# Two-layer graph attention over sparse neighbour lists, with a dense fallback

A Trainium2 kernel in raw Bass, and a series of changes to it. Each change is traced through the code, then its result is given.

The kernel handles 8192 nodes as 64 tiles of 128 rows. In the first pass ScalarE turns adjacency quarters into a mask, TensorE packs it, and VectorE decodes it into neighbour indices, six ordinary slots per row and three shared overflow chunks per tile. SP loads each tile's own rows and Pool gathers the neighbours from `table0` into a four-slot ring `Gt`; VectorE scores, maximises and sums them, ScalarE takes the exponentials, and the result is normalised, staged and stored to `table1`. A second pass gathers from `table1` with the kept indices and adds the query, key and value projections, while a flag sends inputs that do not fit to a dense branch. Engines run fixed per-tile lags and are ordered against each other by counted semaphores.

## The inputs

The reference program's inputs, by name, type and shape:

~~~text
x: float32 [8192, 128]
adj: int32 [8192, 8192]
L0_gnn_W: float32 [128, 128]
L0_gnn_a: float32 [256, 1]
L1_gnn_Wq: float32 [128, 128]
L1_gnn_bq: float32 [128]
L1_gnn_Wk: float32 [128, 128]
L1_gnn_bk: float32 [128]
L1_gnn_Wv: float32 [128, 128]
L1_gnn_bv: float32 [128]
~~~

## The kernel

This version passes the check below. Parts that the changes do not touch are left out, as marked.

~~~python
from contextlib import ExitStack
import concourse.bass as bass
from concourse import mybir
P = 128
F32 = mybir.dt.float32
F16 = mybir.dt.float16
BF16 = mybir.dt.bfloat16
I32 = mybir.dt.int32
U32 = mybir.dt.uint32
U16 = mybir.dt.uint16
ALU = mybir.AluOpType
ACT = mybir.ActivationFunctionType
AX = mybir.AxisListType
NEG = -9000000000000000.0
ALPHA = 0.2
EPS = 1e-05
SEGS = 16
PLACE = 64
PARTS = 8
WORDS = 8 * PARTS
DEPTH = 3
ROUND = 1.5 * 2 ** 29
SLOTS = 24
REGULAR = 6
OVER = SLOTS - REGULAR
OWN = 1 + REGULAR
CHUNKS = 3
ROWS = OWN + CHUNKS
QCOLS = CHUNKS * 128
GROUP = 4
QUARTERS = 4
WIDTH = 132
LISTED = 129
DEALT = 155
def two_layer_graph_attention(nc, x, adj, W, a, Wq, bq, Wk, bk, Wv, bv, out):
    N, D = x.shape
    assert D == P and N == SEGS * 512
    T = N // P
    G = T // GROUP
    SCALE = float(D) ** -0.5
    DE = D + 1
    QUARTER = N // QUARTERS
    x_tiles = x.rearrange("(t p) d -> p t d", p=P)
    out_tiles = out.rearrange("(t p) d -> p t d", p=P)
    col = lambda v: v.rearrange("(p o) -> p o", o=1)
    table0 = nc.dram_tensor("table0", [N + 1, WIDTH], F32, kind="Internal").ap()
    table1 = nc.dram_tensor("table1", [N + 1, D], F32, kind="Internal").ap()
    with ExitStack() as ctx:
        ARENA = 53000
        arena = ctx.enter_context(nc.sbuf_tensor("arena", [P, ARENA], F32))
        psum = ctx.enter_context(nc.psum_tensor("psum", [P, 8, 512], F32))
        sem = lambda name: ctx.enter_context(nc.semaphore(name))
        top = [0]
        def place(shape, dt=F32):
            count = 1
            for n in shape:
                count *= n
            words = -(-count * (2 if dt in (BF16, F16, U16) else 4) // 4)
            words += words % 2
            v = arena[:, top[0]:top[0] + words]
            top[0] += words
            assert top[0] <= ARENA, top
            if dt != F32:
                v = v.bitcast(dt)
            v = v[:, 0:count]
            names = "abcd"[:len(shape)]
            if len(shape) > 1:
                v = v.rearrange(f"p ({' '.join(names)}) -> p {' '.join(names)}",
                                **{k: n for k, n in zip(names, shape)})
            return v
        X = place([T, D])
# ... lines 72 to 92 left out
        idx_all = place([T, ROWS - 1], U32)
        slot_all = place([T, CHUNKS])
        pad_all = place([T, 1 + SLOTS], BF16)
        iota_q = place([CHUNKS])
        iota_over = place([OVER])
        iota_odd = place([QCOLS], F16)
        mine = place([GROUP, QCOLS])
        dist = place([2, QCOLS], F16)
        hot = place([GROUP, CHUNKS, OVER])
        owned_list = place([GROUP, CHUNKS, DEALT])
        owned = owned_list[:, :, :, 0:P]
        early = top[0]
        Gt = place([GROUP, ROWS, WIDTH])
        weighted = place([CHUNKS, P])
        acc_sb = place([2, WIDTH])
        l10 = place([2, ROWS])
        slot_e = place([2, CHUNKS, OVER])
        S = place([2, 1 + SLOTS])
        neg_max = place([2, 1])
# ... lines 112 to 208 left out
        V = [bank(0), bank(1)]
# ... lines 210 to 343 left out
        WCH = 512
        WCHUNKS = N // WCH
        PER_QUARTER = max(QUARTER // WCH, 1)
        WTILES = WCH // P
# ... lines 348 to 350 left out
        PICK, LATE, DONE = 3, 6, 7
        PAIRS = T // 2
        UNITS = T // 2
        def live(t, lag):
            return not isinstance(t, int) or 0 <= t - lag < T
        def at_least(eng, what, n):
            if not isinstance(n, int) or n > 0:
                eng.wait_ge(what, n)
        def unrolled(body, end):
            for g in range(end):
                body(g)
        def bodies(eng, body, lo, hi, end):
            for g in range(lo):
                body(g)
            with eng.Fori(lo, hi) as g:
                body(g)
            for g in range(hi, end):
                body(g)
# ... lines 369 to 379 left out
        def _(sp):
# ... lines 381 to 393 left out
            def load_self(v, k):
                sp.dma_start(Gt[:, k, 0, :], table0[bass.ds(v * P + 1, P), :]).then_inc(self_in[k], 16)
            def load_group(g):
                for b in range(GROUP):
# ... lines 398 to 401 left out
                            load_adj(s + 2, b % 2, q)
                    if isinstance(s, int) and s == 5:
                        sp.wait_ge(zeros_in, 32)
                        for k in range(4):
                            sp.wait_ge(table0_in[k], 16 * UNITS // 4)
                        load_self(0, 0)
                    if not isinstance(s, int) or 5 <= s < T + 4:
                        at_least(sp, summed, s - 7)
                        load_self(s - 4, b)
                    if b == 2 and (not isinstance(g, int) or 0 <= g - 3 < G):
                        sp.wait_ge(stage_done, (g - 2) * GROUP)
                        sp.dma_start(table1[1:N + 1, :].rearrange("(t p) d -> p t d", p=P)
                                     [:, bass.ds((g - 3) * GROUP, GROUP), :], stage[:, :, :]).then_inc(table1_in, 16)
            bodies(sp, load_group, 4, 15, 19)
            sp.wait_ge(flag_done, 1)
            whole = sp.value_load(flag[0:1, 0:1], min_val=0, max_val=1)
            with sp.If(whole > 0):
                sp.wait_ge(x_done, T)
                sp.wait_ge(stage_done, T)
                sp.wait_ge(table1_in, 16 * G)
                sp.dma_start(X[:, :, :], x_tiles).then_inc(w_x_again, 16)
                for layer in range(2):
                    def load_whole(t, first):
# ... lines 425 to 435 left out
            with sp.Else():
                sp.wait_ge(table1_in, 16 * G)
                def write_out(g):
                    sp.wait_ge(x_done, T + (g + 1) * GROUP)
                    sp.dma_start(out_tiles[:, bass.ds(g * GROUP, GROUP), :], X[:, bass.ds(g * GROUP, GROUP), :])\
                      .then_inc(out_written, 16)
                def own_rows(g):
                    for b in range(GROUP):
                        t = g * GROUP + b
                        sp.wait_ge(summed, T + t - 3)
                        sp.dma_start(Gt[:, b, 0, 0:D], table1[bass.ds(t * P + 1, P), :]).then_inc(self_in[b], 16)
                    if not isinstance(g, int) or g >= 2:
                        write_out(g - 2)
# ... lines 449 to 453 left out
        def _(pool):
# ... lines 455 to 467 left out
            nc.gpsimd.memset(wh_rows[:, :, :, :], 1.0).then_inc(pool_consts, 1)
            nc.gpsimd.memset(Gt[:, GROUP - 1, ROWS - 1, :], 0.0).then_inc(pool_consts, 1)
            nc.gpsimd.iota(iota_over[:, :], pattern=[[1, OVER]], base=0, **small).then_inc(pool_consts, 1)
            nc.gpsimd.iota(part_c[:, :], pattern=[[PLACE, PARTS], [0, 8]], base=0, **small).then_inc(pool_consts, 1)
            nc.gpsimd.iota(scratch_p, pattern=[[0, PARTS], [1, PLACE]], base=0, **small).then_inc(pool_consts, 1)
            nc.gpsimd.iota(scratch_q, pattern=[[1, QCOLS]], base=0, **small).then_inc(pool_consts, 1)
            nc.gpsimd.iota(iota_q[:, :], pattern=[[P, CHUNKS]], base=0, channel_multiplier=1,
                           allow_small_or_imprecise_dtypes=True).then_inc(pool_consts, 1)
            pool.wait_ge(pool_consts, 15)
            pool.dma_start(table0[0:1, :], zeros).then_inc(zeros_in, 16)
            pool.dma_start(table1[0:1, :], zeros[:, 0:D]).then_inc(zeros_in, 16)
            for i in range(UNITS):
                pool.wait_ge(wh_kept, i + 1)
                pool.dma_start(table0[1 + 2 * P * i:1 + 2 * P * (i + 1), :].rearrange("(t p) d -> p t d", p=P),
                               wh_rows[:, i % 4, :, :]).then_inc(table0_in[i % 4], 16)
            for k in range(4):
                pool.wait_ge(table0_in[k], 16 * UNITS // 4)
            pool.wait_ge(zeros_in, 32)
            for v in range(T):
                if v >= GROUP:
                    pool.wait_ge(summed, v - 3)
                pool.wait_ge(idx_done, v + 1)
                for c in range(ROWS - 1):
                    pool.indirect_dma_start(Gt[:, v % GROUP, c + 1, :], None, table0,
                                            bass.IndirectOffsetOnAxis(idx_all[:, v, c:c + 1], 0))\
                        .then_inc(rows_in[v % GROUP], 16)
            pool.wait_ge(flag_done, 1)
            whole = pool.value_load(flag[0:1, 0:1], min_val=0, max_val=1)
            with pool.If(whole > 0):
                for layer in range(2):
                    with pool.Fori(0, WCHUNKS) as i:
                        pool.wait_ge(w_h_done, (i + 1) * WTILES + layer * T)
                        nc.gpsimd.tensor_copy(wH[:, bass.ds(i * WTILES, WTILES), :], wstage[:, :, :]).then_inc(w_h_kept, 1)
                    pool.wait_ge(w_ht_done, (layer + 1) * WCHUNKS)
                    def copy_rows(i, first):
                        if layer or not first:
                            pool.wait_ge(w_u_done, i + layer * T)
                        nc.gpsimd.tensor_copy(wrows[:, :], wHT[:, bass.ds(i * P, P)]).then_inc(w_rows_done, 1)
                    counted(pool, T, copy_rows)
            with pool.Else():
                pool.wait_ge(summed, T)
                nc.gpsimd.memset(Gt[:, :, :, D:DE], 1.0).then_inc(ones_in_rows, 1)
                pool.wait_ge(ones_in_rows, 1)
                pool.wait_ge(table1_in, 16 * G)
                for t in range(T):
                    pool.wait_ge(summed, T + t - 3)
                    for c in range(ROWS - 1):
                        pool.indirect_dma_start(Gt[:, t % GROUP, c + 1, 0:D], None, table1,
                                                bass.IndirectOffsetOnAxis(idx_all[:, t, c:c + 1], 0))\
                            .then_inc(rows_in[t % GROUP], 16)
        @block.vector
        def _(dve):
            dve.wait_ge(consts_in, 16 * 9)
            dve.wait_ge(pool_consts, 15)
            nc.vector.tensor_scalar(spread[:, 0, :], ones[:, 0:D], bq_c, None, ALU.mult).then_inc(spread_done, 1)
            nc.vector.tensor_scalar(spread[:, 1, :], ones[:, 0:D], a2_c, None, ALU.mult).then_inc(spread_done, 1)
            nc.vector.tensor_copy(wk_bk[:, 0:D], wk_sb).then_inc(spread_done, 1)
            nc.vector.tensor_copy(wk_bk[:, D:DE], bk_c).then_inc(spread_done, 1)
            nc.vector.tensor_copy(ident16[:, :], ident[:, :]).then_inc(dve_consts, 1)
            nc.vector.tensor_copy(upto[:, :], hT[:, 0, 0:P]).then_inc(dve_consts, 1)
# ... lines 528 to 532 left out
            for k in range(GROUP):
                nc.vector.tensor_copy(dealt[:, k, 0:P], ident[:, :]).then_inc(dve_consts, 1)
            for s in range(SEGS):
                nc.vector.tensor_scalar(shifted[:, s, :], ident[:, :], float(PLACE * 2 ** s), None, ALU.mult)\
                  .then_inc(dve_consts, 1)
            DVE_CONSTS = 9 + SEGS
            dve.wait_ge(diag_in, 16)
            nc.vector.tensor_scalar(neg_diag[:, :], diag[:, :], 0.0, -1.0, ALU.max, ALU.mult).then_inc(dve_consts, 1)
            nc.vector.tensor_scalar(self_s1[:, :, 0], diag[:, :], 0.0, None, ALU.is_gt).then_inc(dve_consts, 1)
            dve.wait_ge(dve_consts, DVE_CONSTS + 2)
# ... lines 543 to 591 left out
            def keep_rows(i):
                ps = bank(4 + i % 2)[:, 0:2 * (D + 2)].rearrange("p (n d) -> p n d", n=2)
                dve.wait_ge(wh_done, i + 1)
                nc.vector.tensor_copy(self_s1[:, 2 * i:2 * i + 2, 1], ps[:, :, D + 1]).then_inc(s1_kept, 1)
                at_least(dve, table0_in[i % 4], 16 * (i // 4))
                nc.vector.tensor_copy(wh_rows[:, i % 4, :, 0:D + 2], ps).then_inc(wh_kept, 1)
# ... lines 598 to 603 left out
            DECODE = 11
            def decode(pair, k, tile):
                step = [0]
                def done(ins):
                    ins.then_inc(decoded, 1)
                    step[0] += 1
                def after(n):
                    dve.wait_ge(decoded, DECODE * pair + n)
# ... lines 612 to 644 left out
            def list_tile(tile, pair):
                k, to = tile % 2, dealt[:, tile % GROUP, LISTED:LISTED + SLOTS]
                dve.wait_ge(decoded, DECODE * (pair + 1))
                nc.vector.max(cand[:, k, WORDS:WORDS + 8], second[:, :, k, :]).then_inc(second_done, 1)
                dve.wait_ge(second_done, tile + 1)
                now = cand[:, k, :]
                for n in range(SLOTS // 8):
                    nc.vector.max(to[:, 8 * n:8 * n + 8], now).then_inc(list_top, 1)
                    if n + 1 < SLOTS // 8:
                        dve.wait_ge(list_top, SLOTS // 8 * tile + n + 1)
                        nc.vector.match_replace(cand2[:, n, :], to[:, 8 * n:8 * n + 8], now, -200000.0).then_inc(list_rest, 1)
                        dve.wait_ge(list_rest, (SLOTS // 8 - 1) * tile + n + 1)
                        now = cand2[:, n, :]
            def count(tile, r, pair):
                at = bass.ds(tile, 2)
                dve.wait_ge(list_top, SLOTS // 8 * (tile + 2))
                nc.vector.tensor_scalar(is_listed[:, :, :], dealt[:, r:r + 2, LISTED:LISTED + SLOTS], 0.0, None, ALU.is_gt)\
                  .then_inc(count_done, 1)
                dve.wait_ge(count_done, 4 * pair + 1)
                nc.vector.tensor_reduce(count_all[:, at], is_listed[:, :, :], AX.X, ALU.add).then_inc(count_done, 1)
                dve.wait_ge(count_done, 4 * pair + 2)
                nc.vector.tensor_scalar(over16[:, :], count_all[:, at], -float(REGULAR), 0.0, ALU.add, ALU.max)\
                  .then_inc(count_done, 1)
                nc.vector.tensor_scalar(len_all[:, at], count_all[:, at], -float(REGULAR), 0.0, ALU.add, ALU.max)\
                  .then_inc(count_done, 1)
                nc.vector.tensor_copy(dealt[:, r:r + 2, P:DEALT:DEALT - 1 - P], self_s1[:, at, :]).then_inc(count_kept, 1)
            def split(tile, r, pair):
                at = bass.ds(tile, 2)
                dve.wait_ge(ends_done, pair + 1)
                nc.vector.tensor_tensor(dealt[:, r:r + 2, LISTED + SLOTS], ends_ps, over16[:, :], ALU.subtract).then_inc(split_done, 1)
                nc.vector.scalar_tensor_tensor(out=mid_all[:, at], in0=ends_ps, scalar=-2.0, in1=over16[:, :],
                                               op0=ALU.mult, op1=ALU.add).then_inc(split_done, 1)
                nc.vector.tensor_scalar(end_all[:, at], ends_ps, 1.0, None, ALU.mult).then_inc(split_done, 1)
            def mark(v, b):
                dve.wait_ge(dist_done, v + 1)
                nc.vector.tensor_scalar(mine[:, b, :], dist[:, b % 2, :], len_all[:, v:v + 1], None, ALU.is_lt)\
                  .then_inc(mine_done, 1)
            PICK_STEPS = 5
            def pick(v, b):
                ps = owned_list[:, b, :, :]
                at = bass.ds(v, 1)
                cut = lambda w: w.rearrange("p o (c k) -> p (o c) k", k=1)
                def after(n):
                    dve.wait_ge(pick_done, PICK_STEPS * v + n)
                over = LISTED + REGULAR
                dve.wait_ge(owned_done, v + 1)
                nc.vector.tensor_tensor(slot_all[:, at, :], one(iota_q), one(ps[:, :, LISTED + SLOTS]), ALU.subtract)\
                  .then_inc(pick_done, 1)
                nc.vector.tensor_scalar(pad_all[:, at, :], one(dealt[:, b, P:LISTED + SLOTS]), 0.0, NEG, ALU.is_le, ALU.mult)\
                  .then_inc(pick_done, 1)
                after(1)
                nc.vector.tensor_tensor(hot[:, b, :, :], one(iota_over).to_broadcast([P, CHUNKS, OVER]),
                                        cut(slot_all[:, at, :]).to_broadcast([P, CHUNKS, OVER]), ALU.is_equal)\
                  .then_inc(pick_done, 1)
                after(3)
                nc.vector.tensor_tensor(picked[:, :, :], hot[:, b, :, :], ps[:, :, over:LISTED + SLOTS], ALU.mult)\
                  .then_inc(pick_done, 1)
                after(4)
                nc.vector.tensor_reduce(dealt[:, b, over:over + CHUNKS], picked[:, :, :], AX.X, ALU.add).then_inc(pick_done, 1)
                after(5)
                nc.vector.tensor_scalar(idx_all[:, v, :], dealt[:, b, LISTED:over + CHUNKS], 0.0, float(N), ALU.max, ALU.min)\
                  .then_inc(idx_done, 1)
            cut_k = lambda w, k: w.rearrange("p (c o) -> p c o", o=1).to_broadcast([P, w.shape[1], k])
            def spread_scores(tt, k, r):
                dve.wait_ge(score_done, tt + 1)
                nc.vector.tensor_tensor(slot_e[:, k, :, :], hot[:, r, :, :], cut_k(l10[:, k, OWN:ROWS], OVER), ALU.mult)\
                  .then_inc(slot_e_done, 1)
            def score0(u, k, r, n):
                dve.wait_ge(rows_in[r], 16 * (ROWS - 1) * n)
                dve.wait_ge(self_in[r], 16 * n)
                nc.vector.tensor_scalar(e10[:, 0:OWN], Gt[:, r, 0:OWN, D], self_s1[:, u, 1:2], None, ALU.add).then_inc(e_done, 1)
                nc.vector.tensor_tensor(e10[:, OWN:ROWS], Gt[:, r, OWN:ROWS, D], owned_list[:, r, :, DEALT - 1], ALU.add)\
                  .then_inc(e_done, 1)
                dve.wait_ge(e_done, 2 * u + 2)
                nc.vector.scalar_tensor_tensor(out=l10[:, k, :], in0=e10[:, :], scalar=ALPHA, in1=e10[:, :],
                                               op0=ALU.mult, op1=ALU.max).then_inc(score_done, 1)
                spread_scores(u, k, r)
            def maxima(tt, k):
                nc.vector.tensor_tensor(S[:, k, 0:OWN], l10[:, k, 0:OWN], pad_all[:, tt % T, 0:OWN], ALU.add).then_inc(s_done, 1)
                dve.wait_ge(scattered, tt + 1)
                nc.vector.tensor_tensor(S[:, k, OWN:], by_slot_ps[k], pad_all[:, tt % T, OWN:], ALU.add).then_inc(s_done, 1)
                dve.wait_ge(s_done, 2 * tt + 2)
                nc.vector.tensor_reduce(neg_max[:, k, :], S[:, k, :], AX.X, ALU.max, negate=True).then_inc(max_done, 1)
            def below(tt, k):
                dve.wait_ge(max_spread, tt + 1)
                nc.vector.tensor_tensor(gap[:, k, :], l10[:, k, OWN:ROWS], max_ps[k], ALU.add).then_inc(gap_done, 1)
            def weigh(tt, k, r):
                dve.wait_ge(p_done, 2 * tt + 2)
# ... lines 733 to 735 left out
            def add_slot(tt, k, r, c, width):
                if c:
                    dve.wait_ge(chained, OWN * tt + c)
                    nc.vector.scalar_tensor_tensor(out=acc_sb[:, k, 0:width], in0=Gt[:, r, c, 0:width], scalar=p10[:, k, c:c + 1],
                                                   in1=acc_sb[:, k, 0:width], op0=ALU.mult, op1=ALU.add).then_inc(chained, 1)
                else:
                    nc.vector.tensor_scalar(acc_sb[:, k, 0:width], Gt[:, r, 0, 0:width], p10[:, k, 0:1], None, ALU.mult)\
                      .then_inc(chained, 1)
            def total(tt, k, width):
                dve.wait_ge(acc_done, tt + 1)
                dve.wait_ge(chained, OWN * (tt + 1))
                nc.vector.tensor_tensor(acc_sb[:, k, 0:width], acc_ps[k][:, 0:width], acc_sb[:, k, 0:width], ALU.add)\
                  .then_inc(summed, 1)
                dve.wait_ge(summed, tt + 1)
                nc.vector.reciprocal(rinv[:, k, :], acc_sb[:, k, width - 1:width]).then_inc(rinv_done, 1)
            def finish(w, tt, k):
                at = bass.ds(w, 1)
                at_least(dve, x_done, tt - 1)
                dve.wait_ge(post_done, tt + 1)
                nc.vector.scalar_tensor_tensor(out=y[:, k, :], in0=zexp[:, k, :], scalar=1.0, in1=pos[:, k, :],
                                               op0=ALU.min, op1=ALU.add).then_inc(y_done, 1)
                dve.wait_ge(y_done, tt + 1)
                nc.vector.scalar_tensor_tensor(out=X[:, at, :], in0=y[:, k:k + 1, :], scalar=-1.0, in1=X[:, at, :],
                                               op0=ALU.add, op1=ALU.add).then_inc(x_done, 1)
            def measure(w, b):
                dve.wait_ge(x_done, w + 1)
                nc.vector.bn_stats(stats[:, b, :], X[:, bass.ds(w, 1), :]).then_inc(stats_done, 1)
            def moments(g):
                def after(n):
                    dve.wait_ge(moment1, 9 * g + n)
# ... lines 766 to 776 left out
                def after(n):
                    dve.wait_ge(moment1, 9 * g + n)
# ... lines 779 to 791 left out
            def survey(g):
                for b in range(GROUP):
# ... lines 794 to 813 left out
                    if live(t, DONE):
                        total(w, w % 2, D + 3)
                    if t < 3:
                        for i in range(12 * t, min(12 * t + 12, UNITS)):
                            keep_turned(i)
                            if i:
                                keep_rows(i - 1)
                        if t == 2:
                            keep_rows(UNITS - 1)
                    if live(t, PICK):
                        pick(v, v % GROUP)
                    if live(t, 1):
                        pair = (t - 1) // 2
                        if b % 2:
                            decode(pair, pair % 2, t - 1)
                        list_tile(t - 1, pair)
                        if b % 2 == 0:
                            count(t - 2, (t - 2) % GROUP, pair)
                    if live(t, DONE):
                        finish(w, w, w % 2)
                        measure(w, w % GROUP)
                    if live(t, LATE):
                        below(u, u % 2)
                    if b == 3 and 0 <= g - 2 < G:
                        polish(g - 2)
                    if b == 2 and 0 <= g - 2 < G:
                        moments(g - 2)
                    if t == T + 3:
# ... lines 842 to 845 left out
            def judge():
                dve.wait_ge(mask_done, QUARTERS * T)
                dve.wait_ge(split_done, 3 * PAIRS)
                nc.vector.tensor_reduce(sums[:, :], sum_all[:, :, :], AX.X, ALU.add).then_inc(bad_done, 1)
                nc.vector.tensor_tensor(counts[:, :], count_all[:, :], self_s1[:, :, 0], ALU.add).then_inc(bad_done, 1)
                nc.vector.tensor_scalar(is_over[:, :], end_all[:, :], float(QCOLS), None, ALU.is_gt).then_inc(bad_done, 1)
                dve.wait_ge(bad_done, 2)
                nc.vector.tensor_tensor(sums[:, :], sums[:, :], counts[:, :], ALU.not_equal).then_inc(bad_done, 1)
                nc.vector.tensor_scalar(is_bare[:, :], counts[:, :], 1.0, None, ALU.is_lt).then_inc(bad_done, 1)
                dve.wait_ge(bad_done, 5)
                nc.vector.tensor_reduce(bad[:, 0:1], sums[:, :], AX.X, ALU.max).then_inc(bad_done, 1)
                nc.vector.tensor_reduce(bad[:, 1:2], is_over[:, :], AX.X, ALU.max).then_inc(bad_done, 1)
                nc.vector.tensor_reduce(bad[:, 2:3], is_bare[:, :], AX.X, ALU.max).then_inc(bad_done, 1)
                dve.wait_ge(bad_done, 8)
                nc.vector.tensor_reduce(bad_row[:, :], bad[:, :], AX.X, ALU.max).then_inc(bad_done, 1)
            unrolled(survey, 19)
            dve.wait_ge(flag_done, 1)
            whole = dve.value_load(flag[0:1, 0:1], min_val=0, max_val=1)
            with dve.If(whole > 0):
# ... lines 865 to 885 left out
                for layer in range(2):
# ... lines 887 to 895 left out
                    with dve.Fori(0, T) as i:
# ... lines 897 to 900 left out
                        for q in range(QUARTERS):
# ... lines 902 to 915 left out
                            nc.vector.tensor_tensor_reduce(out=piece, in0=piece, in1=penalty[:, :], scale=1.0,
                                                           scalar=-3.0e38, op0=ALU.add, op1=ALU.max,
                                                           accum_out=wpmax[:, q:q + 1]).then_inc(w_masked, 1)
                        dve.wait_ge(w_masked, QUARTERS * t + QUARTERS)
                        nc.vector.tensor_reduce(wnmax[:, :], wpmax[:, :], AX.X, ALU.max).then_inc(w_pmax_done, 1)
                        dve.wait_ge(w_pmax_done, t + 1)
                        nc.vector.tensor_scalar(wnmax[:, :], wnmax[:, :], -1.0, None, ALU.mult).then_inc(w_nmax_done, 1)
# ... lines 923 to 930 left out
                        dve.wait_ge(w_z_done, t + 1)
                        nc.vector.tensor_scalar(wzneg[:, :], wz[:, :], 0.0, None, ALU.min).then_inc(w_zneg_done, 1)
                        nc.vector.tensor_scalar(wzpos[:, :], wz[:, :], 0.0, -1.0, ALU.max, ALU.add).then_inc(w_zpos_done, 1)
                        dve.wait_ge(w_zexp_done, t + 1)
                        dve.wait_ge(w_zpos_done, t + 1)
                        nc.vector.tensor_tensor(wzpos[:, :], wzpos[:, :], wzexp[:, :], ALU.add).then_inc(w_y_done, 1)
                        dve.wait_ge(w_y_done, t + 1)
                        nc.vector.tensor_tensor(X[:, bass.ds(i, 1), :], X[:, bass.ds(i, 1), :],
                                                wzpos.rearrange("p (o d) -> p o d", o=1), ALU.add).then_inc(w_x_done, 1)
            with dve.Else():
                def prepare(t, b):
                    at = bass.ds(t, 1)
                    nc.vector.tensor_tensor(hot[:, b, :, :], one(iota_over).to_broadcast([P, CHUNKS, OVER]),
                                            slot_all[:, at, :].rearrange("p o (c k) -> p (o c) k", k=1)
                                            .to_broadcast([P, CHUNKS, OVER]), ALU.is_equal).then_inc(hot_done, 1)
                    dve.wait_ge(dist_done, T + t + 1)
                    nc.vector.tensor_scalar(mine[:, b, :], dist[:, b % 2, :], len_all[:, at], None, ALU.is_lt)\
                      .then_inc(mine_done, 1)
                def keep_u(t, b):
                    dve.wait_ge(u_done, t + 1)
                    nc.vector.scalar_tensor_tensor(out=u_row[:, b, P:], in0=u_ps, scalar=SCALE, in1=scaled_bias[:, :],
                                                   op0=ALU.mult, op1=ALU.add).then_inc(u_kept, 1)
                def score1(u, b, k, n):
                    dve.wait_ge(rows_in[b], 16 * (ROWS - 1) * n)
                    dve.wait_ge(self_in[b], 16 * n)
                    dve.wait_ge(own_done, u + 1)
                    for c in range(CHUNKS):
                        ins = nc.vector.tensor_tensor_reduce(out=prod[:, OWN + c, :], in0=Gt[:, b, OWN + c, 0:DE],
                                                             in1=uq_ps[k][:, c, :], scale=1.0, scalar=0.0, op0=ALU.mult,
                                                             op1=ALU.add, accum_out=l10[:, k, OWN + c:OWN + c + 1])
                    ins.then_inc(score_done, 1)
                    spread_scores(T + u, k, b)
                    for c in range(OWN):
                        ins = nc.vector.tensor_tensor_reduce(out=prod[:, c, :], in0=Gt[:, b, c, 0:DE], in1=u_row[:, b, P:],
                                                             scale=1.0, scalar=0.0, op0=ALU.mult, op1=ALU.add,
                                                             accum_out=l10[:, k, c:c + 1])
                    ins.then_inc(e_done, 1)
                def attend(g):
                    for b in range(GROUP):
                        t = g * GROUP + b
                        r, k = (b - 2) % GROUP, b % 2
                        back, m = (b - 3) % GROUP, (b - 3) % 2
                        if live(t, 1):
                            keep_u(t - 1, (b - 1) % GROUP)
                        if live(t, 2):
                            score1(t - 2, r, k, G + g + (b - 2) // GROUP + 1)
                        if live(t, 3):
                            dve.wait_ge(p_done, 2 * (T + t - 3) + 1)
                            for c in range(OWN):
                                add_slot(T + t - 3, m, back, c, DE)
                        if live(t, 2):
                            dve.wait_ge(e_done, 2 * T + t - 1)
                            maxima(T + t - 2, k)
                        if live(t, 3):
                            total(T + t - 3, m, DE)
                        if live(t, 0):
                            prepare(t, b)
                        if live(t, 2):
                            below(T + t - 2, k)
                        if live(t, 4):
                            finish(t - 4, T + t - 4, k)
                nc.vector.tensor_scalar(scaled_bias[:, :], mix_bias[:, 1, :], SCALE, None, ALU.mult).then_inc(dve_consts, 1)
                dve.wait_ge(dve_consts, DVE_CONSTS + 3)
                unrolled(attend, G + 1)
        @block.scalar
        def _(act):
            flat = adj.rearrange("n m -> (n m)")
            act.dma_start(diag[:, :], flat[0:N * N:N + 1].rearrange("(t p) -> p t", p=P),
                          allow_slow_non_contiguous=True).then_inc(diag_in, 16)
            act.preload_act_table_set("natural_log_exp_and_others")
            act.wait_ge(pool_consts, 15)
            def read_quarter(tile, k, q, nth):
                act.wait_ge(adj_in[k][q], 16 * nth)
                nc.scalar.activation(mask[:, k, q * QUARTER:(q + 1) * QUARTER], adj_sb[:, k, q, :], ACT.Relu,
                                     accum_out=sum_all[:, bass.ds(tile, 1), q:q + 1].rearrange("p o c -> p (o c)"))\
                  .then_inc(mask_done, 1)
            def start_rows(i):
                at_least(act, h_turned, i - 1)
                for n in range(2):
                    m = 2 * i + n
                    nc.scalar.activation(h_rows[:, i % 2, n, :], X[:, m, :], ACT.Relu, bias=shift[:, m:m + 1],
                                         scale=rstd[:, m:m + 1]).then_inc(h_done, 1)
            def measure_spans(t):
                nc.scalar.activation(dist[:, t % 2, :], iota_odd[:, :], ACT.Abs, bias=mid_all[:, t:t + 1]).then_inc(dist_done, 1)
# ... lines 1015 to 1018 left out
            act.wait_ge(root0_done, 1)
            nc.scalar.activation(sd[:, :], sd[:, :], ACT.Exp, scale=-0.5).then_inc(root0_done, 1)
            read_quarter(1, 1, 0, 1)
            act.wait_ge(shift0_done, 1)
            def post(tt, k, src):
                act.wait_ge(rinv_done, tt + 1)
                nc.scalar.activation(pos[:, k, :], src, ACT.Relu, scale=rinv[:, k, :])
                nc.scalar.activation(zexp[:, k, :], src, ACT.Exp, scale=rinv[:, k, :]).then_inc(post_done, 1)
            def prob_rows(tt, k):
                act.wait_ge(max_done, tt + 1)
                nc.scalar.activation(p10[:, k, 0:OWN], S[:, k, 0:OWN], ACT.Exp, bias=neg_max[:, k, :]).then_inc(p_done, 1)
            def prob_over(tt, k):
                act.wait_ge(gap_done, tt + 1)
                nc.scalar.activation(p10[:, k, OWN:ROWS], gap[:, k, :], ACT.Exp).then_inc(p_done, 1)
            def survey(g):
                for b in range(GROUP):
                    t = g * GROUP + b
                    u, v, w = t - LATE, t - PICK, t - DONE
                    def quarter(q):
                        m = t + 2 if q == 0 else t + 1
                        if m < T:
                            if q == 0:
                                act.wait_ge(packed, m - 1)
                            read_quarter(m, m % 2, q, m // 2 + 1)
                    if live(t, DONE):
                        prob_over(w, w % 2)
                    if live(t, PICK):
                        act.wait_ge(split_done, 3 * (v // 2 + 1))
                        at_least(act, mine_done, v - 1)
                        measure_spans(v)
                    quarter(1)
                    quarter(2)
                    if live(t, PICK):
                        act.wait_ge(deal_done, v + 1)
                        nc.scalar.activation(owned_list[:, v % GROUP, :, :], deal_ps[v % 2], ACT.Identity).then_inc(owned_done, 1)
                    if live(t, LATE):
                        prob_rows(u, u % 2)
                    if live(t, DONE):
                        post(w, w % 2, acc_sb[:, w % 2, 0:D])
                    quarter(3)
                    if t < 3:
                        for i in range(12 * t, min(12 * t + 12, UNITS)):
                            start_rows(i)
                    if b == 3 and 0 <= g - 2 < G:
                        act.wait_ge(moment1, 9 * (g - 2) + 5)
                        nc.scalar.activation(m_root[:, :], m_var[:, :], ACT.Ln, bias=eps[:, 0:1]).then_inc(root_done, 1)
                        act.wait_ge(root_done, 2 * (g - 2) + 1)
                        nc.scalar.activation(m_root[:, :], m_root[:, :], ACT.Exp, scale=-0.5).then_inc(root_done, 1)
                    if b < 2 and 0 <= g - 3 < G:
                        if b == 0:
                            act.wait_ge(shift_done, g - 2)
                            at_least(act, table1_in, 16 * (g - 3))
                        for n in (2 * b, 2 * b + 1):
                            nc.scalar.activation(stage[:, n:n + 1, :], X[:, bass.ds((g - 3) * GROUP + n, 1), :], ACT.Relu,
                                                 bias=m_shift[:, n:n + 1], scale=m_rstd[:, n:n + 1]).then_inc(stage_done, 1)
                    quarter(0)
            unrolled(survey, 19)
            act.wait_ge(flag_done, 1)
            whole = act.value_load(flag[0:1, 0:1], min_val=0, max_val=1)
            with act.If(whole > 0):
                def rows_h(m, to, signal):
                    nc.scalar.activation(to, X[:, bass.ds(m, 1), :], ACT.Relu, bias=shift_w[:, bass.ds(m, 1)],
                                         scale=rstd_w[:, bass.ds(m, 1)]).then_inc(signal, 1)
                for layer in range(2):
                    base = layer * T
# ... lines 1084 to 1126 left out
                def attend(g):
                    for b in range(GROUP):
                        t = g * GROUP + b
                        k = b % 2
                        if live(t, -1):
                            if t >= 1:
                                act.wait_ge(mine_done, T + t)
                            measure_spans(t + 1)
                        if live(t, 4):
                            act.wait_ge(rinv_done, T + t - 3)
                            nc.scalar.activation(accn[:, k, :], acc_sb[:, k, 0:D], ACT.Identity, scale=rinv[:, k, :])\
                              .then_inc(accn_done, 1)
                        if live(t, 1):
                            act.wait_ge(own_done, t)
                            nc.scalar.activation(owned[:, (b - 1) % GROUP, :, :], own_ps[(b - 1) % 2], ACT.Identity)\
                              .then_inc(owned_done, 1)
                        if live(t, 0):
                            act.wait_ge(h_col_done, t + 1)
                            nc.scalar.activation(h_col[:, b % 2, :], h_col_ps, ACT.Identity).then_inc(h_col_sb, 1)
                        if live(t, 4):
                            act.wait_ge(acc_turned, t - 3)
                            nc.scalar.activation(accT[:, k, :], accT_ps[k], ACT.Identity).then_inc(accT_done, 1)
                        if live(t, 2):
                            prob_rows(T + t - 2, k)
                        if live(t, 4):
                            act.wait_ge(o_done, t - 3)
                            nc.scalar.activation(pos[:, k, :], o_ps[k], ACT.Relu)
                            nc.scalar.activation(zexp[:, k, :], o_ps[k], ACT.Exp).then_inc(post_done, 1)
                        if live(t, 2):
                            prob_over(T + t - 2, k)
                            weigh_owners(T + t - 2, k, (b - 2) % GROUP)
# ... lines 1158 to 1311 left out
                def attend(g):
                    for b in range(GROUP):
                        t = g * GROUP + b
                        r, k = (b - 2) % GROUP, b % 2
                        if live(t, 3):
                            at_least(pe, post_done, T + t - 4)
                            sum_up(T + t - 3, (b - 3) % 2, (b - 3) % GROUP, DE)
                        if live(t, 4):
                            pe.wait_ge(accn_done, t - 3)
                            nc.tensor.transpose(accT_ps[k], accn[:, k, :], ident[:, :]).then_inc(acc_turned, 1)
                        if live(t, 1):
                            j, m = (b - 1) % GROUP, (b - 1) % 2
                            pe.wait_ge(mine_done, T + t)
                            pe.wait_ge(u_kept, t)
                            for c in range(CHUNKS):
                                mine_c = mine[:, j, c * P:(c + 1) * P]
                                nc.tensor.matmul(own_ps[m][:, c, :], mine_c, ident[:, :], start=True, stop=True)
                                last = nc.tensor.matmul(uq_ps[m][:, c, :], mine_c, u_row[:, j, P:], start=True, stop=True)
                            last.then_inc(own_done, 1)
                        if live(t, 0):
                            pe.wait_ge(self_in[b], 16 * (G + g + 1))
                            at_least(pe, u_kept, t)
                            nc.tensor.transpose(h_col_ps, Gt[:, b, 0, 0:D], ident[:, :]).then_inc(h_col_done, 1)
                        if live(t, 2):
                            scatter(T + t - 2, k, r)
                        if live(t, 4):
                            pe.wait_ge(accT_done, t - 3)
                            nc.tensor.matmul(o_ps[k], accT[:, k, :], proj[:, 1, :], start=True, stop=False)
                            nc.tensor.matmul(o_ps[k], ones[0:1, 0:P], bvrow[0:1, :], start=False, stop=True).then_inc(o_done, 1)
                        if live(t, 0):
                            pe.wait_ge(h_col_sb, t + 1)
                            nc.tensor.matmul(u_ps, h_col[:, b % 2, :], mix[:, 1, :], start=True, stop=True).then_inc(u_done, 1)
                        if live(t, 2):
                            spread_max(T + t - 2, k, r)
                unrolled(attend, G + 1)
_INS = ['x', 'adj', 'L0_gnn_W', 'L0_gnn_a', 'L1_gnn_Wq', 'L1_gnn_bq', 'L1_gnn_Wk', 'L1_gnn_bk', 'L1_gnn_Wv', 'L1_gnn_bv']
_OUTS = [((8192, 128), 'float32')]
def kernel(**inputs):
# ... lines 1350 to 1355 left out
    for name in _INS:
        a = _np.ascontiguousarray(inputs[name])
        arrays[f"in_{name}_dram"] = a
        args.append(nc.dram_tensor(f"in_{name}_dram", a.shape, _mybir.dt.from_np(a.dtype), kind="ExternalInput").ap())
    for i, (shape, dtype) in enumerate(_OUTS):
        dt = _mybir.dt.from_np(_np.dtype(dtype))
        args.append(nc.dram_tensor(f"out_{i}_dram", shape, dt, kind="ExternalOutput").ap())
# ... lines 1363 to 1366 left out
~~~

## The check

Each version is built for the chip and then run in the instruction-level simulator with its race detector on. The run must end, and the outputs must be finite and agree with the reference within bounds. A version can fail by a data race (a PSUM bank conflict among them), a semaphore race, a deadlock, NaN or inf, wrong values, a read of memory that it has not written, or a refusal by the build. The simulator fills memory that was never written with NaN and refuses most reads of bytes that still belong to an earlier tile.

## Change 1, to the kernel above

~~~diff
--- before.py
+++ after.py
@@ -99,6 +99,7 @@
         mine = place([GROUP, QCOLS])
         dist = place([2, QCOLS], F16)
         hot = place([GROUP, CHUNKS, OVER])
+        idx_now = place([GROUP, ROWS - 1], U32)
         owned_list = place([GROUP, CHUNKS, DEALT])
         owned = owned_list[:, :, :, 0:P]
         early = top[0]
@@ -489,7 +490,7 @@
                 pool.wait_ge(idx_done, v + 1)
                 for c in range(ROWS - 1):
                     pool.indirect_dma_start(Gt[:, v % GROUP, c + 1, :], None, table0,
-                                            bass.IndirectOffsetOnAxis(idx_all[:, v, c:c + 1], 0))\
+                                            bass.IndirectOffsetOnAxis(idx_now[:, v % GROUP, c:c + 1], 0))\
                         .then_inc(rows_in[v % GROUP], 16)
             pool.wait_ge(flag_done, 1)
             whole = pool.value_load(flag[0:1, 0:1], min_val=0, max_val=1)
@@ -511,9 +512,10 @@
                 pool.wait_ge(table1_in, 16 * G)
                 for t in range(T):
                     pool.wait_ge(summed, T + t - 3)
+                    pool.wait_ge(idx_done, T + t + 1)
                     for c in range(ROWS - 1):
                         pool.indirect_dma_start(Gt[:, t % GROUP, c + 1, 0:D], None, table1,
-                                                bass.IndirectOffsetOnAxis(idx_all[:, t, c:c + 1], 0))\
+                                                bass.IndirectOffsetOnAxis(idx_now[:, t % GROUP, c:c + 1], 0))\
                             .then_inc(rows_in[t % GROUP], 16)
         @block.vector
         def _(dve):
@@ -679,7 +681,7 @@
                 dve.wait_ge(dist_done, v + 1)
                 nc.vector.tensor_scalar(mine[:, b, :], dist[:, b % 2, :], len_all[:, v:v + 1], None, ALU.is_lt)\
                   .then_inc(mine_done, 1)
-            PICK_STEPS = 5
+            PICK_STEPS = 6
             def pick(v, b):
                 ps = owned_list[:, b, :, :]
                 at = bass.ds(v, 1)
@@ -702,8 +704,10 @@
                 after(4)
                 nc.vector.tensor_reduce(dealt[:, b, over:over + CHUNKS], picked[:, :, :], AX.X, ALU.add).then_inc(pick_done, 1)
                 after(5)
-                nc.vector.tensor_scalar(idx_all[:, v, :], dealt[:, b, LISTED:over + CHUNKS], 0.0, float(N), ALU.max, ALU.min)\
+                nc.vector.tensor_scalar(idx_now[:, b, :], dealt[:, b, LISTED:over + CHUNKS], 0.0, float(N), ALU.max, ALU.min)\
                   .then_inc(idx_done, 1)
+                dve.wait_ge(idx_done, v + 1)
+                nc.vector.tensor_copy(idx_all[:, at, :], idx_now[:, b:b + 1, :]).then_inc(pick_done, 1)
             cut_k = lambda w, k: w.rearrange("p (c o) -> p c o", o=1).to_broadcast([P, w.shape[1], k])
             def spread_scores(tt, k, r):
                 dve.wait_ge(score_done, tt + 1)
@@ -820,8 +824,6 @@
                                 keep_rows(i - 1)
                         if t == 2:
                             keep_rows(UNITS - 1)
-                    if live(t, PICK):
-                        pick(v, v % GROUP)
                     if live(t, 1):
                         pair = (t - 1) // 2
                         if b % 2:
@@ -829,6 +831,8 @@
                         list_tile(t - 1, pair)
                         if b % 2 == 0:
                             count(t - 2, (t - 2) % GROUP, pair)
+                    if live(t, PICK):
+                        pick(v, v % GROUP)
                     if live(t, DONE):
                         finish(w, w, w % 2)
                         measure(w, w % GROUP)
@@ -938,6 +942,8 @@
                         nc.vector.tensor_tensor(X[:, bass.ds(i, 1), :], X[:, bass.ds(i, 1), :],
                                                 wzpos.rearrange("p (o d) -> p o d", o=1), ALU.add).then_inc(w_x_done, 1)
             with dve.Else():
+                def publish(t, b):
+                    nc.vector.tensor_copy(idx_now[:, b:b + 1, :], idx_all[:, bass.ds(t, 1), :]).then_inc(idx_done, 1)
                 def prepare(t, b):
                     at = bass.ds(t, 1)
                     nc.vector.tensor_tensor(hot[:, b, :, :], one(iota_over).to_broadcast([P, CHUNKS, OVER]),
@@ -970,6 +976,8 @@
                         t = g * GROUP + b
                         r, k = (b - 2) % GROUP, b % 2
                         back, m = (b - 3) % GROUP, (b - 3) % 2
+                        if live(t, -1):
+                            publish(t + 1, (b + 1) % GROUP)
                         if live(t, 1):
                             keep_u(t - 1, (b - 1) % GROUP)
                         if live(t, 2):
@@ -991,6 +999,7 @@
                             finish(t - 4, T + t - 4, k)
                 nc.vector.tensor_scalar(scaled_bias[:, :], mix_bias[:, 1, :], SCALE, None, ALU.mult).then_inc(dve_consts, 1)
                 dve.wait_ge(dve_consts, DVE_CONSTS + 3)
+                publish(0, 0)
                 unrolled(attend, G + 1)
         @block.scalar
         def _(act):
~~~

The change gathers rows through a new ring `idx_now` of `GROUP` slots, which `pick` fills and copies to `idx_all` and `publish` refills in the second layer, and it runs `pick` after `count`. Two things are to be checked: whether each `idx_now` slot is rewritten only after the gathers reading it have ended, and whether every wait on `idx_done` and `pick_done` names the count its write reaches.

`pick(v, b)` writes `idx_now[:, b, :]` with `b` equal to v % 4, so it replaces tile v-4. It runs at step v+3, below `total(w, w % 2, D + 3)` with w = v-4. That total sums rows scored by `score0`, which held VectorE at `rows_in[r], 16 * (ROWS - 1) * n`, so the nine gathers had ended. In the second layer `publish(t + 1, ...)` replaces tile t-3, whose `score1` awaited `rows_in` one step earlier; tiles 0 to 3 replace first-layer tiles 60 to 63, which VectorE has already summed in `survey`.

`idx_done` rises once per `pick`, to v+1, then once per `publish` for tiles 0 to 63, to T+t+1; Pool awaits those numbers. `pick_done` rises six times per tile, matching `PICK_STEPS = 6`, and the copy to `idx_all` awaits `idx_done, v + 1`. `publish` reads `idx_all` behind `dve_consts, DVE_CONSTS + 3`, raised by an instruction issued after all 64 copies; the Trainium skill's page "PSUM — Partial Sum Buffer" calls VectorE's queue strict FIFO.

At step t `list_tile` and `count` write `dealt` slots (t-1) % 4 and (t-2) % 4, while `pick` uses (t-3) % 4. The new order touches disjoint slots.

Verdict: it passes the check.

Result: the version passed the check.

## Change 2, on top of change 1

~~~diff
--- before.py
+++ after.py
@@ -409,11 +409,11 @@
                     if not isinstance(s, int) or 5 <= s < T + 4:
                         at_least(sp, summed, s - 7)
                         load_self(s - 4, b)
-                    if b == 2 and (not isinstance(g, int) or 0 <= g - 3 < G):
-                        sp.wait_ge(stage_done, (g - 2) * GROUP)
+                    if b == 0 and (not isinstance(g, int) or 0 <= g - 4 < G):
+                        sp.wait_ge(stage_done, (g - 3) * GROUP)
                         sp.dma_start(table1[1:N + 1, :].rearrange("(t p) d -> p t d", p=P)
-                                     [:, bass.ds((g - 3) * GROUP, GROUP), :], stage[:, :, :]).then_inc(table1_in, 16)
-            bodies(sp, load_group, 4, 15, 19)
+                                     [:, bass.ds((g - 4) * GROUP, GROUP), :], stage[:, :, :]).then_inc(table1_in, 16)
+            bodies(sp, load_group, 4, 15, 20)
             sp.wait_ge(flag_done, 1)
             whole = sp.value_load(flag[0:1, 0:1], min_val=0, max_val=1)
             with sp.If(whole > 0):
@@ -956,21 +956,22 @@
                     dve.wait_ge(u_done, t + 1)
                     nc.vector.scalar_tensor_tensor(out=u_row[:, b, P:], in0=u_ps, scalar=SCALE, in1=scaled_bias[:, :],
                                                    op0=ALU.mult, op1=ALU.add).then_inc(u_kept, 1)
+                PRODUCTS = (OWN + 1) // 2 + CHUNKS
                 def score1(u, b, k, n):
                     dve.wait_ge(rows_in[b], 16 * (ROWS - 1) * n)
                     dve.wait_ge(self_in[b], 16 * n)
+                    for c in range(0, OWN, 2):
+                        end = min(c + 2, OWN)
+                        nc.vector.tensor_tensor(prod[:, c:end, :], Gt[:, b, c:end, 0:DE],
+                                                u_row[:, b:b + 1, P:].to_broadcast([P, end - c, DE]), ALU.mult)\
+                          .then_inc(e_done, 1)
                     dve.wait_ge(own_done, u + 1)
                     for c in range(CHUNKS):
-                        ins = nc.vector.tensor_tensor_reduce(out=prod[:, OWN + c, :], in0=Gt[:, b, OWN + c, 0:DE],
-                                                             in1=uq_ps[k][:, c, :], scale=1.0, scalar=0.0, op0=ALU.mult,
-                                                             op1=ALU.add, accum_out=l10[:, k, OWN + c:OWN + c + 1])
-                    ins.then_inc(score_done, 1)
+                        nc.vector.tensor_tensor(prod[:, OWN + c, :], Gt[:, b, OWN + c, 0:DE], uq_ps[k][:, c, :], ALU.mult)\
+                          .then_inc(e_done, 1)
+                    dve.wait_ge(e_done, 2 * T + PRODUCTS * (u + 1))
+                    nc.vector.tensor_reduce(l10[:, k, :], prod[:, :, :], AX.X, ALU.add).then_inc(score_done, 1)
                     spread_scores(T + u, k, b)
-                    for c in range(OWN):
-                        ins = nc.vector.tensor_tensor_reduce(out=prod[:, c, :], in0=Gt[:, b, c, 0:DE], in1=u_row[:, b, P:],
-                                                             scale=1.0, scalar=0.0, op0=ALU.mult, op1=ALU.add,
-                                                             accum_out=l10[:, k, c:c + 1])
-                    ins.then_inc(e_done, 1)
                 def attend(g):
                     for b in range(GROUP):
                         t = g * GROUP + b
@@ -987,7 +988,6 @@
                             for c in range(OWN):
                                 add_slot(T + t - 3, m, back, c, DE)
                         if live(t, 2):
-                            dve.wait_ge(e_done, 2 * T + t - 1)
                             maxima(T + t - 2, k)
                         if live(t, 3):
                             total(T + t - 3, m, DE)
~~~

The change issues each `table1` store in the next group at `b == 0`, and replaces the fused products in `score1` with multiplies and one `tensor_reduce`, dropping the `e_done` wait before `maxima`. Two things are to be checked: whether every read of `u_row`, `prod` and `l10` is ordered behind its write, and whether SP and ACT always reach the `stage_done` and `table1_in` counts they await.

`score1(t - 2, ...)` now reads `u_row` ahead of its `own_done` wait. In step t `keep_u` first awaits `u_done` at t, and PE issued that matmul after awaiting `u_kept` at t-1, so tile t-2's row is kept. For tile 63, `score1(62)` in step 64 awaits products issued behind `keep_u(63)` on the same VectorE FIFO. The products raise `e_done` 4 + 3 = 7 times, equal to `PRODUCTS`, on top of 2T from `score0`, so `2 * T + PRODUCTS * (u + 1)` covers all of `prod`. One reduce writes all ten of `l10`; `spread_scores` awaits its `score_done`, and `maxima` and the next products stand behind that wait.

SP at group g, `b == 0`, awaits `stage_done` at 4(g-3), which ACT completes in group g-1 at b = 1. ACT at group g awaits `table1_in` at 16(g-3), the stores of groups 0 to g-4, the last issued at SP step 4g. SP's `summed` wait there, 4g-7 (there is none from g = 17 on), comes from VectorE step 4g-1. Twenty trips store groups 0 to 15, so `16 * G` is reached.

Verdict: it passes the check.

Result: the version passed the check.

## Change 3, on top of change 2

~~~diff
--- before.py
+++ after.py
@@ -988,6 +988,7 @@
                             for c in range(OWN):
                                 add_slot(T + t - 3, m, back, c, DE)
                         if live(t, 2):
+                            dve.wait_ge(e_done, 2 * T + t - 1)
                             maxima(T + t - 2, k)
                         if live(t, 3):
                             total(T + t - 3, m, DE)
@@ -999,7 +1000,6 @@
                             finish(t - 4, T + t - 4, k)
                 nc.vector.tensor_scalar(scaled_bias[:, :], mix_bias[:, 1, :], SCALE, None, ALU.mult).then_inc(dve_consts, 1)
                 dve.wait_ge(dve_consts, DVE_CONSTS + 3)
-                publish(0, 0)
                 unrolled(attend, G + 1)
         @block.scalar
         def _(act):
@@ -1051,6 +1051,7 @@
                             read_quarter(m, m % 2, q, m // 2 + 1)
                     if live(t, DONE):
                         prob_over(w, w % 2)
+                    quarter(1)
                     if live(t, PICK):
                         act.wait_ge(split_done, 3 * (v // 2 + 1))
                         at_least(act, mine_done, v - 1)
~~~

The change adds an `e_done` wait before `maxima` in `attend`, removes the `publish(0, 0)` call ahead of the loop, and adds a `quarter(1)` call before `measure_spans` in ACT's `survey`. Two things are to be checked: whether `idx_done` reaches each count the gathers await with that tile's indices in `idx_now`, and whether `mask_done` rises once per quarter, as its waiters assume.

In `attend`, `publish(t + 1, ...)` runs under `if live(t, -1):` for t = 0 to 62. That fills tiles 1 to 63 and raises `idx_done` 63 times, from 64 to 127. Pool awaits `idx_done, T + t + 1`. Tile 0's count of 65 is supplied by tile 1's publish while slot 0 still holds first-layer tile 60, and tile 63's count of 128 never comes. This fault lies in the `Else` branch, after `survey`. The added `e_done` wait asks 2T+t-1, below the 2T+7(t-1) that `score1` has just awaited.

ACT's `survey` now calls `quarter(1)` above and below `measure_spans(v)`. At t = 0 both calls give m = 1, and the `PICK` block between them is not live. So `read_quarter(1, 1, 1, 1)` is issued twice, each behind the same `adj_in` count of 16. Both write `mask[:, 1, 2048:4096]` and the same element of `sum_all`, and ACT awaits no `mask_done` between them.

No semaphore wait orders the second write behind the first: a data race in the first survey step, long before the second layer. `mask_done` also gains 63 surplus increments.

Verdict: it fails with a data race.

Result: the version failed with a data race.

~~~text
RaceCondition: Single-core race (core 0)
WRITE(arena) without proper synchronization with prior op WRITE(arena) which is Activation instruction #9, but this WRITE is only synchronized with Activation instructions through #7.
Prior Instruction I-15150 : ACT Activation wait:S[adj_in11]>=16 out=[dt.bfloat16@arena_set+89344:[[106000, 128], [1, 2048]], dt.float32@arena_set+9879:[[53000, 128], [1, 1]]] in=[dt.int32@arena_set+33408:[[53000, 128], [1, 2048]], 0, 1, 0] func=ActivationFunctionType.Relu  update:S[mask_done]++1
Current Instruction I-15152 : ACT Activation wait:S[adj_in11]>=16 out=[dt.bfloat16@arena_set+89344:[[106000, 128], [1, 2048]], dt.float32@arena_set+9879:[[53000, 128], [1, 1]]] in=[dt.int32@arena_set+33408:[[53000, 128], [1, 2048]], 0, 1, 0] func=ActivationFunctionType.Relu  update:S[mask_done]++1
~~~

## Change 4, to the kernel above

~~~diff
--- before.py
+++ after.py
@@ -1046,7 +1046,6 @@
                         act.wait_ge(split_done, 3 * (v // 2 + 1))
                         at_least(act, mine_done, v - 1)
                         measure_spans(v)
-                    quarter(1)
                     quarter(2)
                     if live(t, PICK):
                         act.wait_ge(deal_done, v + 1)
@@ -1059,7 +1058,7 @@
                     if t < 3:
                         for i in range(12 * t, min(12 * t + 12, UNITS)):
                             start_rows(i)
-                    if b == 3 and 0 <= g - 2 < G:
+                    if b == 2 and 0 <= g - 2 < G:
                         act.wait_ge(moment1, 9 * (g - 2) + 5)
                         nc.scalar.activation(m_root[:, :], m_var[:, :], ACT.Ln, bias=eps[:, 0:1]).then_inc(root_done, 1)
                         act.wait_ge(root_done, 2 * (g - 2) + 1)
~~~

The change removes the `quarter(1)` call from ACT's `survey` and moves the `m_root` Ln and Exp from `b == 3` to `b == 2`. Two things are to be checked: whether every quarter of `mask` and `sum_all` is written and `mask_done` reaches the counts its waiters name, and whether `moment1` reaches `9 * (g - 2) + 5` without needing ACT work that follows that wait.

`quarter(q)` reads tile t+1 for q = 1, 2 and 3, and tile t+2 for q = 0. With the call removed, ACT's `survey`, printed whole, makes only `quarter(2)`, `quarter(3)` and `quarter(0)`. Tiles 1 to 63 lose the `read_quarter` that writes `mask[:, k, 2048:4096]` and `sum_all[..., 1:2]`. Tile 1 is the first to use slot 1 of `mask`; the printed SBUF buffers are views of `arena`.

`mask_done` does not guard this. It is one count, raised by one per read with no quarter attached, so `quarter(2)` of tile 1 supplies the number quarter 1 owed. The packing of tile 1 is released for quarter 1 and reads 2048 columns per partition that hold no data. The count would also end 63 short of the 256 in `judge`, and it is already one short at the last quarter of tile 1's packing, but both waits come after the read of the unwritten quarter.

The `m_root` steps first run at g = 2. There `finish(w, ...)`, ahead of `moments(g - 2)`, needs `post_done`, which ACT raises earlier in that same step. The unwritten quarter is read before this is reached.

Verdict: it reads memory that it has not written, or goes out of bounds.

Result: the version read memory that it had not written, or went out of bounds.

~~~text
RuntimeError: Attempt to read data for sbuf tensor arena (id: 6) accessed memory that's uninitialized
~~~
